# A change to a kernel

A Trainium2 kernel in raw Bass. Each change is traced through the code before it is run; then its result is given, and at the end why.

## The inputs

From the reference program:

~~~python
kernel_name = 'mk_gnn_preln_d4_gnn_r64_4d29ee'
~~~

The reference program's inputs, by name, type and shape:

~~~text
x: float32 [100000, 64]
src: int32 [50000]
dst: int32 [50000]
edge_type_8: int32 [50000]
edge_weight: float32 [50000]
L0_gnn_W_self0: float32 [64, 64]
L0_gnn_W_neigh0: float32 [64, 64]
L0_gnn_b0: float32 [64]
L0_gnn_W_self1: float32 [64, 64]
L0_gnn_W_neigh1: float32 [64, 64]
L0_gnn_b1: float32 [64]
L2_gnn_weight: float32 [8, 64, 64]
L2_gnn_self_loop_w: float32 [64, 64]
~~~

## The kernel

This version passes the check below.

~~~python
import concourse.bass as bass
import numpy as np
from concourse import mybir
from contextlib import ExitStack
N, D, E, REL = 100000, 64, 50000, 8
C, K, U = 4, 3, 4
BLK, CAP, W = 128 * C, 128 * K, C * D
NB = -(-N // BLK)
NROWS = (NB + 1) * BLK
T = -(-E // 128)
CH = 14
T = -(-T // (2 * CH)) * 2 * CH
LEAD = 3
SMAX = NB + E // CAP
ITERS = -(-SMAX // U)
SROOM = (ITERS + 1) * U
J = -(-SROOM // 128)
PW = 5
TRASH = SROOM * CAP
TROWS = TRASH + 256
PC = 16
NP = NB * BLK // (128 * PC)
EPS = 1e-5
ROUND = float(3 << 22)
fp32, i32, bf16 = mybir.dt.float32, mybir.dt.int32, mybir.dt.bfloat16
ALU, ACT, AX = mybir.AluOpType, mybir.ActivationFunctionType, mybir.AxisListType
assert TROWS * PW % 128 == 0 and NB * BLK % (128 * PC) == 0 and 128 * T - E <= 256 and NB + 1 >= 128
def tensors(nc, ctx):
    def sb(name, shape, dt=fp32):
        return ctx.enter_context(nc.sbuf_tensor(name, shape, dt))
    def ps(name, shape):
        return ctx.enter_context(nc.psum_tensor(name, shape, fp32))
    sems = []
    def clear():
        nc.clear_and_free_semaphores(sems)
        nc.all_engine_barrier()
    ctx.callback(clear)
    def sem(name):
        sems.append(nc.alloc_semaphore(name))
        return sems[-1]
    return sb, ps, sem
def place_edges(nc, io, keepers):
    with ExitStack() as ctx:
        sb, ps, sem = tensors(nc, ctx)
        iota, ident, eps = keepers["iota"], keepers["ident"], keepers["eps"]
        keep, fresh, ids, iters = keepers["keep"], keepers["fresh"], keepers["ids"], keepers["iters"]
        iota_i = sb("iota_i", [128, NB + 1], i32)
        pidx_i = sb("pidx_i", [128, J], i32)
        pidx = sb("pidx", [128, J])
        tri, ones = sb("tri", [128, 128]), sb("ones", [128, NB + 1])
        raw = [sb("dst_raw", [128, T], i32), sb("src_raw", [128, T], i32)]
        typ, wgt = sb("typ", [128, T], i32), sb("wgt", [128, T])
        tmp_i = sb("tmp_i", [128, 3, T], i32)
        blk = [sb(f"blk{a}", [128, T]) for a in range(2)]
        load = [sb(f"load{a}", [128, T, PW]) for a in range(2)]
        cur = [sb(f"cur{a}", [128, NB + 1]) for a in range(2)]
        pos = [sb(f"pos{a}", [128, T]) for a in range(2)]
        junk = [sb(f"junk{a}", [128, NB + 1]) for a in range(2)]
        nst, start = sb("nst", [128, NB]), sb("start", [128, NB])
        scan = [sb(f"scan{k}", [128, NB]) for k in range(2)]
        cols = sb("cols", [128, 3, J])
        diag = sb("diag", [128, 3 * J, 128])
        it_i = sb("it_i", [128, 1], i32)
        nothing = sb("nothing", [128, TROWS * PW // 128])
        ring_load = sb("ring_load", [128, 2, CH, PW])
        ring_pos = sb("ring_pos", [128, 2, CH], i32)
        px, pc_, psq, ph = (sb(n, [128, 2, PC, D]) for n in ("px", "pxc", "psq", "ph"))
        pst = sb("pst", [128, 2, 4, PC])
        tot = [ps(f"tot{a}", [128, 512]) for a in range(2)]
        rows = [ps(f"rows{k}", [128, 512]) for k in range(J)]
        iota_made, loaded, filled = sem("iota_made"), sem("edges_loaded"), sem("tables_filled")
        fill_made, order = sem("fill_made"), sem("vector_order")
        hist, hist_done = [sem(f"hist{a}") for a in range(2)], sem("hist_done")
        tot_done, diag_done, rows_done = sem("tot_done"), sem("diag_done"), sem("rows_done")
        ranked = [sem(f"ranked{a}") for a in range(2)]
        ring_made, ring_sent = [sem(f"ring_made{k}") for k in range(2)], [sem(f"ring_sent{k}") for k in range(2)]
        slot_taken = sem("slot_taken")
        x_in = [sem(f"x_in{k}") for k in range(2)]
        h_out = [sem(f"h_out{k}") for k in range(2)]
        centred, squared, varied, rooted, normed, pord = (sem(n) for n in ("centred", "squared", "varied", "rooted", "normed", "norm_order"))
        block = ctx.enter_context(nc.Block())
        x_v = io["x"][0:NP * PC * 128, :].rearrange("(b p c) d -> b p (c d)", p=128, c=PC)
        h_v = io["H0"][0:NP * PC * 128, :].rearrange("(b p c) d -> b p (c d)", p=128, c=PC)
        @block.sync
        def _(sp):
            for raw_t, name in zip((*raw, typ, wgt), ("dst", "src", "etype", "ew")):
                sp.dma_start(raw_t[:, :], io[name].rearrange("(p t) -> p t", t=T)).then_inc(loaded, 16)
            sp.wait_ge(fill_made, 2)
            for a in range(2):
                sp.dma_start(io["tab"][a].rearrange("(p r) w -> p (r w)", p=128), nothing[:, :]).then_inc(filled, 16)
            def load_x(b, u, n):
                sp.dma_start(px[:, u, :, :].rearrange("p c d -> p (c d)"), x_v[b, :, :]).then_inc(x_in[u], 16)
            for b in range(2):
                load_x(b, b, 0)
            for b in range(2, NP):
                sp.wait_ge(centred, b - 1)
                load_x(b, b % 2, 0)
        @block.gpsimd
        def _(pool):
            nc.gpsimd.iota(iota_i[:, :], pattern=[[1, NB + 1]], base=0, channel_multiplier=0).then_inc(iota_made, 1)
            nc.gpsimd.iota(pidx_i[:, :], pattern=[[128, J]], base=0, channel_multiplier=1).then_inc(iota_made, 1)
            nc.gpsimd.memset(nothing[:, :], 0.0).then_inc(fill_made, 1)
            pool.wait_ge(fill_made, 1)
            nc.gpsimd.memset(nothing[:, :].rearrange("p (r w) -> p r w", w=PW)[:, :, 1:2], 1.0).then_inc(fill_made, 1)
            pool.wait_ge(filled, 32)
            def scatter(a, i):
                for u in range(2):
                    n = (T // (2 * CH)) * a + i
                    pool.wait_ge(ranked[a], (2 * i + u + 1) * CH)
                    pool.sem_inc(slot_taken, 1)
                    until(pool, ring_sent[u], n * 16 * CH)
                    nc.gpsimd.tensor_copy(ring_load[:, u, :, :].bitcast(i32),
                                          load[a][:, bass.ds((2 * i + u) * CH, CH), :].bitcast(i32)).then_inc(ring_made[u], 1)
                    nc.gpsimd.tensor_copy(ring_pos[:, u, :], pos[a][:, bass.ds((2 * i + u) * CH, CH)]).then_inc(ring_made[u], 1)
                    pool.wait_ge(ring_made[u], n * 2 + 2)
                    pool.sem_inc(slot_taken, 1)
                    for c in range(CH):
                        nc.gpsimd.indirect_dma_start(
                            out=io["tab"][a], out_offset=bass.IndirectOffsetOnAxis(ap=ring_pos[:, u, c:c + 1], axis=0),
                            in_=ring_load[:, u, c, :], in_offset=None).then_inc(ring_sent[u], 16)
            scatter(0, 0)
            for a in range(2):
                with pool.Fori(1 - a, T // (2 * CH)) as i:
                    scatter(a, i)
            for u in range(2):
                pool.wait_ge(ring_sent[u], 2 * (T // (2 * CH)) * 16 * CH)
        @block.tensor
        def _(pe):
            for a in range(2):
                pe.wait_ge(hist_done, a + 1)
                nc.tensor.matmul(tot[a][:, 0:NB + 1], ones[:, 0:128], cur[a][:, :], start=True, stop=True)
                nc.tensor.matmul(tot[a][:, 256:256 + NB + 1], tri[:, :], cur[a][:, :], start=True, stop=True).then_inc(tot_done, 1)
                pe.wait_ge(diag_done, a + 1)
                for f in range(3):
                    for j in range(J):
                        mm = nc.tensor.matmul(rows[j][:, f * 128:(f + 1) * 128], ones[:, 0:128], diag[:, f * J + j, :], start=True, stop=True)
                mm.then_inc(rows_done, 1)
        @block.scalar
        def _(act):
            for b in range(NP):
                u = b % 2
                act.wait_ge(centred, b + 1)
                if b >= 2:
                    act.wait_ge(varied, b - 1)
                nc.scalar.activation(psq[:, u, :, :], pc_[:, u, :, :], ACT.Square).then_inc(squared, 1)
                act.wait_ge(varied, b + 1)
                nc.scalar.activation(pst[:, u, 2, :], pst[:, u, 1, :], ACT.Sqrt, bias=eps[:, :], scale=1.0 / D).then_inc(rooted, 1)
                act.wait_ge(normed, b + 1)
                act.dma_start(h_v[b, :, :], ph[:, u, :, :].rearrange("p c d -> p (c d)")).then_inc(h_out[u], 16)
            for u in range(2):
                act.wait_ge(h_out[u], 16 * len(range(u, NP, 2)))
        @block.vector
        def _(dve):
            count = [0]
            def link(ins):
                count[0] += 1
                ins.then_inc(order, 1)
                dve.wait_ge(order, count[0])
            v = nc.vector
            v.memset(ones[:, :], 1.0)
            v.memset(eps[:, :], EPS)
            for a in range(2):
                v.memset(cur[a][:, :], 0.0).then_inc(hist[a], 1)
            dve.wait_ge(iota_made, 2)
            v.tensor_copy(iota[:, :], iota_i[:, :])
            link(v.tensor_copy(pidx[:, :], pidx_i[:, :]))
            v.tensor_scalar(tri[:, :], iota[:, 0:128], pidx[:, 0:1], None, ALU.is_gt)
            v.tensor_scalar(ident[:, :], iota[:, 0:128], pidx[:, 0:1], None, ALU.is_equal)
            dve.wait_ge(loaded, 64)
            for a in range(2):
                v.tensor_scalar(tmp_i[:, 0, :], raw[a][:, :], BLK.bit_length() - 1, None, ALU.logical_shift_right)
                v.tensor_scalar(tmp_i[:, 1, :], raw[a][:, :], C.bit_length() - 1, 127, ALU.logical_shift_right, ALU.bitwise_and)
                link(v.tensor_scalar(tmp_i[:, 2, :], raw[a][:, :], C - 1, None, ALU.bitwise_and))
                v.tensor_copy(blk[a][:, :], tmp_i[:, 0, :])
                v.tensor_copy(load[a][:, :, 0].bitcast(i32), raw[1 - a][:, :])
                v.tensor_scalar(load[a][:, :, 1], tmp_i[:, 1, :], -1.0, None, ALU.mult)
                v.tensor_copy(load[a][:, :, 2], tmp_i[:, 2, :])
                v.tensor_copy(load[a][:, :, 3], typ[:, :])
                link(v.tensor_copy(load[a][:, :, 4], wgt[:, :]))
            def tally(a, col, seen):
                dve.wait_ge(hist[a], seen + 1)
                v.scalar_tensor_tensor(out=cur[a][:, :], in0=iota[:, :], scalar=blk[a][:, bass.ds(col, 1)], in1=cur[a][:, :],
                                       op0=ALU.is_equal, op1=ALU.add).then_inc(hist[a], 1)
            def rank(a, col):
                dve.wait_ge(hist[a], T + 1 + col)
                v.scalar_tensor_tensor(out=junk[a][:, :], in0=iota[:, :], scalar=blk[a][:, bass.ds(col, 1)], in1=cur[a][:, :],
                                       op0=ALU.is_equal, op1=ALU.mult, accum_out=pos[a][:, bass.ds(col, 1)]).then_inc(ranked[a], 1)
            def starts(a):
                dve.wait_ge(tot_done, a + 1)
                link(v.tensor_scalar(nst[:, :], tot[a][:, 0:NB], 1.0 / CAP, 0.5 - 0.5 / CAP, ALU.mult, ALU.add))
                link(v.tensor_scalar(nst[:, :], nst[:, :], ROUND, ROUND, ALU.add, ALU.subtract))
                link(v.tensor_scalar(nst[:, :], nst[:, :], 1.0, None, ALU.max))
                link(v.tensor_copy(scan[0][:, :], nst[:, :]))
                s, k = 1, 0
                while s < NB:
                    v.tensor_copy(scan[1 - k][:, 0:s], scan[k][:, 0:s])
                    link(v.tensor_tensor(scan[1 - k][:, s:NB], scan[k][:, s:NB], scan[k][:, 0:NB - s], ALU.add))
                    s, k = 2 * s, 1 - k
                end = scan[k]
                link(v.tensor_tensor(start[:, :], end[:, :], nst[:, :], ALU.subtract))
                link(v.tensor_scalar(cur[a][:, 0:NB], start[:, :], float(CAP), None, ALU.mult))
                v.tensor_tensor(cur[a][:, 0:NB], cur[a][:, 0:NB], tot[a][:, 256:256 + NB], ALU.add)
                v.tensor_scalar(cur[a][:, NB:NB + 1], tot[a][:, 256 + NB:257 + NB], float(TRASH), None, ALU.add)
                for j in range(J):
                    for f, (row, op) in enumerate(((start, ALU.is_le), (start, ALU.is_equal), (end, ALU.is_equal))):
                        if f == 2:
                            link(v.tensor_scalar(pst[:, 0, 0, j:j + 1], pidx[:, j:j + 1], 1.0, None, ALU.add))
                        link(v.scalar_tensor_tensor(out=junk[0][:, 0:NB], in0=row[:, :], scalar=(pst[:, 0, 0, j:j + 1] if f == 2 else pidx[:, j:j + 1]),
                                                    in1=ones[:, 0:NB], op0=op, op1=ALU.mult, accum_out=cols[:, f, j:j + 1]))
                link(v.tensor_scalar(cols[:, 1, :], cols[:, 1, :], -1.0, 1.0, ALU.mult, ALU.add))
                link(v.tensor_scalar(cols[:, 0, :], cols[:, 0, :], 1.0, None, ALU.subtract))
                link(v.scalar_tensor_tensor(out=cols[:, 2, :], in0=cols[:, 0, :], scalar=float(-NB), in1=cols[:, 2, :], op0=ALU.add, op1=ALU.mult))
                link(v.tensor_scalar(cols[:, 2, :], cols[:, 2, :], float(NB), None, ALU.add))
                if a == 1:
                    dve.wait_ge(rows_done, 1)
                for f in range(3):
                    for j in range(J):
                        dg = v.tensor_scalar(diag[:, f * J + j, :], ident[:, :], cols[:, f, j:j + 1], None, ALU.mult)
                        if (f, j) == (2, J - 1):
                            dg.then_inc(diag_done, 1)
                link(v.tensor_copy(it_i[:, :], end[:, NB - 1:NB]))
                link(v.tensor_scalar(it_i[:, :], it_i[:, :], U - 1, None, ALU.add))
                link(v.tensor_scalar(iters[a][:, :], it_i[:, :], U.bit_length() - 1, None, ALU.logical_shift_right))
                dve.wait_ge(rows_done, a + 1)
                for j in range(J):
                    v.tensor_copy(ids[a][:, 0, j * 128:(j + 1) * 128], rows[j][:, 0:128])
                    v.tensor_copy(keep[a][:, j * 128:(j + 1) * 128], rows[j][:, 128:256])
                    v.tensor_scalar(fresh[a][:, j * 128:(j + 1) * 128], rows[j][:, 128:256], -1.0, 1.0, ALU.mult, ALU.add)
                    link(v.tensor_copy(ids[a][:, 1, j * 128:(j + 1) * 128], rows[j][:, 256:384]))
            with dve.Fori(0, T // CH) as i:
                for c in range(CH):
                    tally(0, i * CH + c, i * CH + c)
            dve.wait_ge(hist[0], T + 1)
            link(v.memset(junk[0][:, :], 0.0))
            v.memset(junk[1][:, :], 0.0).then_inc(hist_done, 1)
            starts(0)
            with dve.Fori(0, T // CH) as i:
                for c in range(CH):
                    col = i * CH + c
                    rank(0, col)
                    tally(1, col, col)
                    tally(0, col, T + col)
            dve.wait_ge(hist[1], T + 1)
            link(v.memset(junk[0][:, :], 0.0))
            v.memset(junk[1][:, :], 0.0).then_inc(hist_done, 1)
            starts(1)
            with dve.Fori(0, T // CH) as i:
                for c in range(CH):
                    col = i * CH + c
                    rank(1, col)
                    tally(1, col, T + col)
            n = 0
            def nl(ins):
                nonlocal n
                n += 1
                ins.then_inc(pord, 1)
                dve.wait_ge(pord, n)
            def last(b):
                u = b % 2
                dve.wait_ge(rooted, b + 1)
                nl(v.reciprocal(pst[:, u, 3, :], pst[:, u, 2, :]))
                if b >= 2:
                    dve.wait_ge(h_out[u], 16 * (b // 2))
                v.scalar_tensor_tensor(out=ph[:, u, :, :], in0=pc_[:, u, :, :], scalar=0.0,
                                       in1=pst[:, u, 3, :].unsqueeze(2).to_broadcast([128, PC, D]), op0=ALU.max, op1=ALU.mult).then_inc(normed, 1)
            for b in range(NP):
                u = b % 2
                dve.wait_ge(x_in[u], 16 * (b // 2 + 1))
                nl(v.tensor_reduce(pst[:, u, 0, :], px[:, u, :, :], AX.X, ALU.add))
                nl(v.tensor_scalar(pst[:, u, 0, :], pst[:, u, 0, :], -1.0 / D, None, ALU.mult))
                if b >= 2:
                    dve.wait_ge(normed, b - 1)
                v.tensor_tensor(pc_[:, u, :, :], px[:, u, :, :], pst[:, u, 0, :].unsqueeze(2).to_broadcast([128, PC, D]), ALU.add).then_inc(centred, 1)
                if b >= 1:
                    last(b - 1)
                dve.wait_ge(squared, b + 1)
                v.tensor_reduce(pst[:, u, 1, :], psq[:, u, :, :], AX.X, ALU.add).then_inc(varied, 1)
            last(NP - 1)
def until(eng, sem, count):
    if not (isinstance(count, int) and count <= 0):
        eng.wait_ge(sem, count)
def phase(nc, io, keepers, tag, a, rows_of, h_of, x_of, weights, bias, x_to, h_to,
          degrees=False, weighted=False, relational=False, norm=True):
    with ExitStack() as ctx:
        sb, ps, sem = tensors(nc, ctx)
        iota, ident, eps = keepers["iota"], keepers["ident"], keepers["eps"]
        keep, fresh, ids, iters, dinv = (keepers[n][a] for n in ("keep", "fresh", "ids", "iters", "dinv"))
        sage = bias is not None
        own = weights is not None
        lead = 4 if relational else 3
        q = lambda name: f"{tag}_{name}"
        edges = sb(q("edges"), [128, U, K, PW])
        far = sb(q("far"), [128, U, K, D])
        apart = sb(q("apart"), [128, 2, K, 128])
        place = sb(q("place"), [128, U, K, 128])
        chunk = sb(q("chunk"), [128, U, K, C])
        spread = sb(q("spread"), [128, U, K, W])
        agg = sb(q("agg"), [128, U, W])
        deg = sb(q("deg"), [128, U, C])
        mean = sb(q("mean"), [128, U, W])
        hb, xb = sb(q("hb"), [128, U, W]), sb(q("xb"), [128, U, W])
        turned = sb(q("turned"), [128, 2, 4, 128])
        xn, xc = sb(q("xn"), [128, U, W]), sb(q("xc"), [128, U, W])
        sq, hn, st = sb(q("sq"), [128, U, W]), sb(q("hn"), [128, U, W]), sb(q("st"), [128, U, 4, C])
        ps_sum = [ps(q(f"ps_sum{k}"), [128, 512]) for k in range(2)]
        ps_turn = ps(q("ps_turn"), [128, 4, 128])
        if sage:
            ps_mix = [ps(q(f"ps_mix{k}"), [128, 512]) for k in range(2)]
        if relational:
            kind = sb(q("kind"), [128, U, K, REL])
            by_kind = sb(q("by_kind"), [128, 2, K, REL * D])
            kind_turned = sb(q("kind_turned"), [128, 2, 4, 128])
            ps_kind = [ps(q(f"ps_kind{k}"), [128, 4, 128]) for k in range(2)]
            ps_msg = [ps(q(f"ps_msg{k}"), [128, 512]) for k in range(2)]
        S = lambda name: [sem(q(f"{name}{u}")) for u in range(U)]
        edges_in, far_in, block_in, stored = S("edges_in"), S("far_in"), S("block_in"), S("stored")
        placed, hot, spread_made, summed, added = S("placed"), S("hot"), S("spread_made"), S("summed"), S("added")
        meaned, product_made, mixed = S("meaned"), S("product_made"), S("mixed")
        totalled, centred, squared, varied, rooted, inverted, normed = (S(n) for n in ("totalled", "centred", "squared", "varied", "rooted", "inverted", "normed"))
        turn_made, turn_out = S("turn_made"), S("turn_out")
        distance, taken, primed = sem(q("distance")), sem(q("slot_taken")), sem(q("primed"))
        if degrees:
            counted, clamped, inverse = S("counted"), S("clamped"), S("inverse")
        if relational:
            kind_hot, kinds_made, messages = S("kind_hot"), S("kinds_made"), S("messages")
            kinds_turned, kinds_out = sem(q("kinds_turned")), sem(q("kinds_out"))
        block = ctx.enter_context(nc.Block())
        n_in = int(own) + int(x_of is not None)
        n_out = int(x_to is not None) + int(h_to is not None)
        def view(t):
            return t.rearrange("(b p c) d -> b p (c d)", p=128, c=C)
        def cd(ap):
            return ap.rearrange("p (c d) -> p c d", d=D)
        def wide(ap):
            return ap.unsqueeze(2).to_broadcast([128, C, D])
        def steps(eng, stages):
            for n in range(-lead, U):
                for stage, ahead in stages:
                    if n + ahead >= 0:
                        stage(n + ahead, (n + ahead) % U, (n + ahead) // U)
            with eng.Fori(1, eng.value_load(iters[0:1, 0:1], min_val=1, max_val=ITERS)) as i:
                for u in range(U):
                    for stage, ahead in stages:
                        stage(i * U + (u + ahead), (u + ahead) % U, i + (u + ahead) // U)
        def land(eng, sems, per_use, ahead):
            count = eng.value_load(iters[0:1, 0:1], min_val=1, max_val=ITERS)
            for u in range(U):
                eng.wait_ge(sems[u], (count + (ahead + U - 1 - u) // U) * 16 * per_use)
                eng.sem_inc(taken, 1)
        def before(u, r, back):
            return (u - back) % U, (r + 1 if u >= back else r)
        @block.sync
        def _(sp):
            def fetch(n, u, r):
                until(sp, placed[u], r)
                until(sp, spread_made[u], r)
                sp.dma_start(edges[:, u, :, :].rearrange("p k w -> p (k w)"),
                             io["tab"][a][bass.ds(n * CAP, CAP), :].rearrange("(p k) w -> p (k w)", k=K)).then_inc(edges_in[u], 16)
                b = sp.value_load(ids[0:1, 0, bass.ds(n, 1)], min_val=0, max_val=NB - 1)
                until(sp, mixed[u], r)
                for t, dst in ((h_of if own else None, hb), (x_of, xb)):
                    if t is not None:
                        sp.dma_start(dst[:, u, :], view(io[t])[bass.ds(b, 1), :, :].rearrange("b p w -> (b p) w")).then_inc(block_in[u], 16)
            steps(sp, [(fetch, lead)])
            land(sp, edges_in, 1, lead)
            land(sp, block_in, n_in, lead)
        @block.gpsimd
        def _(pool):
            def gather(n, u, r):
                until(pool, edges_in[u], r * 16 + 16)
                pool.sem_inc(taken, 1)
                until(pool, kinds_made[u] if relational else spread_made[u], r)
                pool.sem_inc(taken, 1)
                for k in range(K):
                    nc.gpsimd.indirect_dma_start(
                        out=far[:, u, k, :], out_offset=None, in_=io[rows_of][0:NB * BLK, :],
                        in_offset=bass.IndirectOffsetOnAxis(ap=edges[:, u, k, 0:1].bitcast(i32), axis=0)).then_inc(far_in[u], 16)
            steps(pool, [(gather, lead)])
            land(pool, far_in, K, lead)
        @block.tensor
        def _(pe):
            def front(n, u, r):
                until(pe, placed[u], r + 1)
                until(pe, spread_made[u], r + 1)
                v, c = before(u, r, 2)
                until(pe, added[v], c)
                p = ps_sum[u % 2]
                for k in range(K):
                    mm = nc.tensor.matmul(p[:, 0:W], place[:, u, k, :], spread[:, u, k, :], start=(k == 0), stop=(k == K - 1 and not relational))
                if relational:
                    until(pe, turn_out[u], r + 1)
                    for j in range(2):
                        mm = nc.tensor.matmul(p[:, j * 128:(j + 1) * 128], turned[:, u % 2, 2 + j, :], keepers[weights][:, 1, :],
                                              start=False, stop=False, skip_group_check=True)
                    mm = nc.tensor.matmul(p[:, 0:W], keepers["ones3"][:, :], keepers["zeros3"][:, :], start=False, stop=True)
                if degrees:
                    for k in range(K):
                        mm = nc.tensor.matmul(p[:, W:W + C], place[:, u, k, :], chunk[:, u, k, :], start=(k == 0), stop=(k == K - 1))
                mm.then_inc(summed[u], 1)
            def turn(n, u, r):
                until(pe, block_in[u], (r + 1) * 16 * n_in)
                v, c = before(u, r, 1)
                until(pe, turn_out[v], c)
                if sage:
                    until(pe, meaned[u], r + 1)
                for s, t in ((0, mean), (1, hb)) if sage else ((1, hb),):
                    for j in range(2):
                        tr = nc.tensor.transpose(ps_turn[:, 2 * s + j, :], t[:, u, j * 128:(j + 1) * 128], ident[:, :])
                tr.then_inc(turn_made[u], 1)
            def product(n, u, r):
                until(pe, turn_out[u], r + 1)
                v, c = before(u, r, 2)
                until(pe, mixed[v], c)
                for j in range(2):
                    half = ps_mix[u % 2][:, j * 128:(j + 1) * 128]
                    nc.tensor.matmul(half, keepers["ones3"][:, :], keepers[bias][:, j * 128:(j + 1) * 128], start=True, stop=False)
                    for s in range(2):
                        mm = nc.tensor.matmul(half, turned[:, u % 2, 2 * s + j, :], keepers[weights][:, s, :], start=False, stop=(s == 1))
                mm.then_inc(product_made[u], 1)
            def messages_of(n, u, r):
                def transpose(k):
                    m = n * K + k
                    if u * K + k >= 2 or not isinstance(n, int):
                        until(pe, kinds_out, m - 1)
                    for j in range(4):
                        t = nc.tensor.transpose(ps_kind[(u * K + k) % 2][:, j, :], by_kind[:, u % 2, k, j * 128:(j + 1) * 128], ident[:, :])
                    t.then_inc(kinds_turned, 1)
                def multiply(k):
                    until(pe, kinds_out, n * K + k + 1)
                    for j in range(4):
                        mm = nc.tensor.matmul(ps_msg[u % 2][:, k * D:(k + 1) * D], kind_turned[:, (u * K + k) % 2, j, :],
                                              keepers["w_rel"][:, j, :], start=(j == 0), stop=(j == 3))
                    return mm
                until(pe, kinds_made[u], r + 1)
                v, c = before(u, r, 2)
                transpose(0)
                for k in range(K):
                    if k + 1 < K:
                        transpose(k + 1)
                    if k == 0:
                        until(pe, spread_made[v], c)
                    mm = multiply(k)
                mm.then_inc(messages[u], 1)
            if relational:
                steps(pe, [(turn, 3), (front, 3), (messages_of, 4)])
            elif sage:
                steps(pe, [(front, 3), (turn, 2), (product, 2)])
            else:
                steps(pe, [(front, 3)])
        @block.scalar
        def _(act):
            def distances(n, u, r):
                until(act, edges_in[u], r * 16 + 16)
                for k in range(K):
                    d = nc.scalar.activation(apart[:, u % 2, k, :], iota[:, 0:128], ACT.Abs, bias=edges[:, u, k, 1:2])
                d.then_inc(distance, 1)
            def placing(n, u, r):
                until(act, summed[u], r)
                until(act, distance, n + 1)
                nc.scalar.activation(place[:, u, :, :], apart[:, u % 2, :, :], ACT.Relu, bias=1.0, scale=-1.0).then_inc(placed[u], 1)
            def squares(n, u, r):
                until(act, centred[u], r + 1)
                until(act, varied[u], r)
                nc.scalar.activation(sq[:, u, :], xc[:, u, :], ACT.Square).then_inc(squared[u], 1)
            def root(n, u, r):
                until(act, varied[u], r + 1)
                nc.scalar.activation(st[:, u, 2, :], st[:, u, 1, :], ACT.Sqrt, bias=eps[:, :], scale=1.0 / D).then_inc(rooted[u], 1)
            def kinds(n, u, r):
                for k in range(K):
                    until(act, kinds_turned, n * K + k + 1)
                    s = (u * K + k) % 2
                    nc.scalar.activation(kind_turned[:, s, :, :], ps_kind[s][:, :, :], ACT.Copy).then_inc(kinds_out, 1)
            def evacuate(n, u, r):
                until(act, turn_made[u], r + 1)
                if sage:
                    nc.scalar.activation(turned[:, u % 2, :, :], ps_turn[:, :, :], ACT.Copy).then_inc(turn_out[u], 1)
                else:
                    v, c = before(u, r, 2)
                    until(act, summed[v], c)
                    nc.scalar.activation(turned[:, u % 2, 2:4, :], ps_turn[:, 2:4, :], ACT.Copy, scale=fresh[:, bass.ds(n, 1)]).then_inc(turn_out[u], 1)
            def activate(n, u, r):
                until(act, product_made[u], r + 1)
                until(act, stored[u], r * 16 * n_out)
                nc.scalar.activation(hn[:, u, :], ps_mix[u % 2][:, 0:W], ACT.Relu).then_inc(mixed[u], 1)
            def store(n, u, r):
                b = act.value_load(ids[0:1, 1, bass.ds(n, 1)], min_val=0, max_val=NB)
                until(act, normed[u] if norm else mixed[u], r + 1)
                for t, src in ((x_to, xn), (h_to, hn)):
                    if t is not None:
                        act.dma_start(view(io[t])[bass.ds(b, 1), :, :].rearrange("b p w -> (b p) w"), src[:, u, :]).then_inc(stored[u], 16)
            place_edge = [(distances, 3), (placing, 3)]
            norms = [(squares, 1), (root, 0)]
            if relational:
                steps(act, [(evacuate, 3), *place_edge, *norms, (kinds, 4), (store, 0)])
            elif sage and norm:
                steps(act, [(squares, 1), *place_edge, (root, 0), (evacuate, 2), (store, 0)])
            elif sage:
                steps(act, [*place_edge, (activate, 1), (evacuate, 2), (store, 0)])
            elif norm:
                steps(act, [(squares, 1), *place_edge, (root, 0), (store, 0)])
            else:
                steps(act, [*place_edge, (store, 0)])
            land(act, stored, n_out, 0)
        @block.vector
        def _(dve):
            v = nc.vector
            def chunks(n, u, r):
                until(dve, edges_in[u], r * 16 + 16)
                until(dve, summed[u], r)
                v.tensor_tensor(chunk[:, u, :, :], edges[:, u, :, 2:3].to_broadcast([128, K, C]),
                                iota[:, 0:C].unsqueeze(1).to_broadcast([128, K, C]), ALU.is_equal).then_inc(hot[u], 1)
            def weigh(n, u, r):
                until(dve, hot[u], 2 * r + 1)
                v.tensor_tensor(chunk[:, u, :, :], chunk[:, u, :, :], edges[:, u, :, 4:5].to_broadcast([128, K, C]), ALU.mult).then_inc(hot[u], 1)
            def spreading(k):
                def stage(n, u, r):
                    if k == 0:
                        until(dve, hot[u], (2 if weighted else 1) * (r + 1))
                        if relational:
                            until(dve, messages[u], r + 1)
                        else:
                            until(dve, far_in[u], (r + 1) * 16 * K)
                    rows = ps_msg[u % 2][:, k * D:(k + 1) * D] if relational else far[:, u, k, :]
                    s = v.tensor_tensor(cd(spread[:, u, k, :]), rows.unsqueeze(1).to_broadcast([128, C, D]), wide(chunk[:, u, k, :]), ALU.mult)
                    if k == K - 1:
                        s.then_inc(spread_made[u], 1)
                return stage
            def kinds_hot(n, u, r):
                until(dve, edges_in[u], r * 16 + 16)
                v.tensor_tensor(kind[:, u, :, :], edges[:, u, :, 3:4].to_broadcast([128, K, REL]),
                                iota[:, 0:REL].unsqueeze(1).to_broadcast([128, K, REL]), ALU.is_equal).then_inc(kind_hot[u], 1)
            def kinds(k):
                def stage(n, u, r):
                    if k == 0:
                        until(dve, kind_hot[u], r + 1)
                        until(dve, far_in[u], (r + 1) * 16 * K)
                        w, c = before(u, r, 2)
                        until(dve, messages[w], c)
                    s = v.tensor_tensor(by_kind[:, u % 2, k, :].rearrange("p (r d) -> p r d", d=D), far[:, u, k, :].unsqueeze(1).to_broadcast([128, REL, D]),
                                        kind[:, u, k, :].unsqueeze(2).to_broadcast([128, REL, D]), ALU.mult)
                    if k == K - 1:
                        s.then_inc(kinds_made[u], 1)
                return stage
            def count(n, u, r):
                until(dve, summed[u], r + 1)
                w, c = before(u, r, 1)
                until(dve, counted[w], c)
                v.scalar_tensor_tensor(out=deg[:, u, :], in0=deg[:, (u - 1) % U, :], scalar=keep[:, bass.ds(n, 1)],
                                       in1=ps_sum[u % 2][:, W:W + C], op0=ALU.mult, op1=ALU.add).then_inc(counted[u], 1)
            def add_up(n, u, r):
                until(dve, summed[u], r + 1)
                w, c = before(u, r, 1)
                until(dve, added[w], c)
                v.scalar_tensor_tensor(out=agg[:, u, :], in0=agg[:, (u - 1) % U, :], scalar=keep[:, bass.ds(n, 1)],
                                       in1=ps_sum[u % 2][:, 0:W], op0=ALU.mult, op1=ALU.add).then_inc(added[u], 1)
            def clamp(n, u, r):
                until(dve, counted[u], r + 1)
                v.tensor_scalar(st[:, u, 3, :], deg[:, u, :], 1.0, None, ALU.max).then_inc(clamped[u], 1)
            def invert(n, u, r):
                until(dve, clamped[u], r + 1)
                v.reciprocal(dinv[:, bass.ds(n, 1), :], st[:, u, 3, :].unsqueeze(1)).then_inc(inverse[u], 1)
            def average(n, u, r):
                if degrees:
                    until(dve, inverse[u], r + 1)
                until(dve, added[u], r + 1)
                v.tensor_tensor(cd(mean[:, u, :]), cd(agg[:, u, :]), wide(dinv[:, bass.ds(n, 1), :].rearrange("p a c -> p (a c)")), ALU.mult).then_inc(meaned[u], 1)
            def mix(n, u, r):
                until(dve, block_in[u], (r + 1) * 16 * n_in)
                until(dve, stored[u], r * 16 * n_out)
                if sage:
                    until(dve, product_made[u], r + 1)
                else:
                    until(dve, added[u], r + 1)
                if own:
                    v.scalar_tensor_tensor(out=xn[:, u, :], in0=ps_mix[u % 2][:, 0:W] if sage else agg[:, u, :], scalar=0.0, in1=xb[:, u, :],
                                           op0=ALU.max, op1=ALU.add).then_inc(mixed[u], 1)
                else:
                    v.tensor_tensor(xn[:, u, :], agg[:, u, :], xb[:, u, :], ALU.add).then_inc(mixed[u], 1)
            def total(n, u, r):
                until(dve, mixed[u], r + 1)
                v.tensor_reduce(st[:, u, 0, :], cd(xn[:, u, :]), AX.X, ALU.add, negate=True).then_inc(totalled[u], 1)
            def centre(n, u, r):
                until(dve, totalled[u], r + 1)
                v.scalar_tensor_tensor(out=cd(xc[:, u, :]), in0=wide(st[:, u, 0, :]), scalar=1.0 / D, in1=cd(xn[:, u, :]),
                                       op0=ALU.mult, op1=ALU.add).then_inc(centred[u], 1)
            def variance(n, u, r):
                until(dve, squared[u], r + 1)
                v.tensor_reduce(st[:, u, 1, :], cd(sq[:, u, :]), AX.X, ALU.add).then_inc(varied[u], 1)
            def reciprocal(n, u, r):
                until(dve, rooted[u], r + 1)
                v.reciprocal(st[:, u, 3, :], st[:, u, 2, :]).then_inc(inverted[u], 1)
            def last(n, u, r):
                until(dve, inverted[u], r + 1)
                v.scalar_tensor_tensor(out=cd(hn[:, u, :]), in0=cd(xc[:, u, :]), scalar=0.0, in1=wide(st[:, u, 3, :]),
                                       op0=ALU.max, op1=ALU.mult).then_inc(normed[u], 1)
            v.memset(agg[:, U - 1, :], 0.0).then_inc(primed, 1)
            v.memset(deg[:, U - 1, :], 0.0).then_inc(primed, 1)
            until(dve, primed, 2)
            s0, s1, s2 = ((spreading(k), 3) for k in range(K))
            if tag == "A":
                steps(dve, [(chunks, 3), (count, 2), (add_up, 2), (clamp, 2), s0, (invert, 2), s1, (average, 2), s2])
            elif relational:
                steps(dve, [(kinds_hot, 4), (mix, 1), (chunks, 3), (total, 1), (variance, 0), (centre, 1), (add_up, 2),
                            (kinds(0), 4), (reciprocal, 0), s0, s1, (last, 0), s2, (kinds(1), 4), (kinds(2), 4)])
            elif norm:
                steps(dve, [(mix, 1), (chunks, 3), (total, 1), (variance, 0), (centre, 1), (add_up, 2), s0, (reciprocal, 0),
                            *([(average, 2)] if sage else []), s1, (last, 0), s2])
            else:
                steps(dve, [(chunks, 3), (mix, 1), *([(weigh, 3)] if weighted else []), (add_up, 2), s0, s1, s2])
def load_weights(nc, io, keepers):
    with ExitStack() as ctx:
        sb, _, sem = tensors(nc, ctx)
        cleared, loaded, parts, moved, order = (sem(n) for n in ("weights_cleared", "weights_loaded", "bias_parts", "parts_moved", "bias_order"))
        bias, part, rest = sb("bias_row", [1, 2, W]), sb("bias_part", [1, 2, 3, W], bf16), sb("bias_rest", [1, 2, W])
        pairs = (("w_sage0", "sage0"), ("w_sage1", "sage1"), ("w_self", "own"))
        block = ctx.enter_context(nc.Block())
        @block.gpsimd
        def _(pool):
            for _, dst in pairs:
                nc.gpsimd.memset(keepers[dst][:, :, :], 0.0).then_inc(cleared, 1)
        @block.sync
        def _(sp):
            sp.dma_start(bias[:, 0, :], io["b0"].unsqueeze(0)).then_inc(loaded, 16)
            sp.dma_start(bias[:, 1, :], io["b1"].unsqueeze(0)).then_inc(loaded, 16)
            sp.wait_ge(loaded, 32)
            sp.wait_ge(cleared, len(pairs))
            for name, dst in pairs:
                for half in range(2):
                    own = slice(D * half, D * half + D)
                    sp.dma_start(keepers[dst][own, :, own], io[name].rearrange("s i o -> i s o")).then_inc(loaded, 16)
            for j in range(REL // 2):
                for half in range(2):
                    sp.dma_start(keepers["w_rel"][D * half:D * half + D, j, :], io["w_rel"][2 * j + half, :, :]).then_inc(loaded, 16)
            sp.wait_ge(parts, 2)
            for b in range(2):
                for k in range(3):
                    sp.dma_start(keepers[f"b{b}"][k:k + 1, :], part[:, b, k, :]).then_inc(moved, 16)
            sp.wait_ge(loaded, 16 * (2 + 2 * len(pairs) + REL))
            sp.wait_ge(moved, 16 * 6)
        @block.vector
        def _(dve):
            v = nc.vector
            v.memset(keepers["zeros3"][:, :], 0.0)
            v.memset(keepers["ones3"][:, :], 1.0).then_inc(parts, 1)
            dve.wait_ge(loaded, 32)
            v.tensor_copy(part[:, :, 0, :], bias[:, :, :]).then_inc(order, 1)
            dve.wait_ge(order, 1)
            v.tensor_tensor(rest[:, :, :], bias[:, :, :], part[:, :, 0, :], ALU.subtract).then_inc(order, 1)
            dve.wait_ge(order, 2)
            v.tensor_copy(part[:, :, 1, :], rest[:, :, :]).then_inc(order, 1)
            dve.wait_ge(order, 3)
            v.tensor_tensor(rest[:, :, :], rest[:, :, :], part[:, :, 1, :], ALU.subtract).then_inc(order, 1)
            dve.wait_ge(order, 4)
            v.tensor_copy(part[:, :, 2, :], rest[:, :, :]).then_inc(parts, 1)
def build(nc, io):
    with ExitStack() as ctx:
        def sb(name, shape, dt=fp32):
            return ctx.enter_context(nc.sbuf_tensor(name, shape, dt))
        for name in ("H0", "H1", "X1", "H3", "X2", "H4", "X3", "H5"):
            io[name] = nc.dram_tensor(name, (NROWS, D), fp32).ap()
        io["tab"] = [nc.dram_tensor(f"placed_{a}", (TROWS, PW), fp32).ap() for a in ("dst", "src")]
        keepers = {
            "iota": sb("iota", [128, NB + 1]), "ident": sb("ident", [128, 128]), "eps": sb("eps", [128, 1]),
            "keep": [sb(f"keep{a}", [128, J * 128]) for a in range(2)],
            "fresh": [sb(f"fresh{a}", [128, J * 128]) for a in range(2)],
            "ids": [sb(f"ids{a}", [128, 2, J * 128], i32) for a in range(2)],
            "iters": [sb(f"iters{a}", [128, 1], i32) for a in range(2)],
            "dinv": [sb("dinv", [128, J * 128, C])] * 2,
            "sage0": sb("w_sage0", [128, 2, 2 * D]), "sage1": sb("w_sage1", [128, 2, 2 * D]), "own": sb("w_own", [128, 2, 2 * D]),
            "w_rel": sb("w_rel", [128, REL // 2, D]), "ones3": sb("ones3", [3, 128], bf16), "zeros3": sb("zeros3", [3, W], bf16),
            "b0": sb("b0", [3, W], bf16), "b1": sb("b1", [3, W], bf16),
        }
        load_weights(nc, io, keepers)
        place_edges(nc, io, keepers)
        phase(nc, io, keepers, "A", 0, "H0", "H0", None, "sage0", "b0", None, "H1", degrees=True, norm=False)
        phase(nc, io, keepers, "B", 0, "H1", "H1", "x", "sage1", "b1", "X1", "H3")
        phase(nc, io, keepers, "C", 1, "H3", None, "X1", None, None, "X2", "H4")
        phase(nc, io, keepers, "D", 0, "H4", "H4", "X2", "own", None, "X3", "H5", relational=True)
        phase(nc, io, keepers, "E", 0, "H5", None, "X3", None, None, "out", None, weighted=True, norm=False)
def kernel(**inputs):
    import numpy as np
    import concourse.bacc as bacc
    from concourse.bass_utils import run_bass_kernel_spmd as run
    def padded(a, n, fill):
        out = np.full((n, *a.shape[1:]), fill, a.dtype)
        out[:len(a)] = a
        return out
    g = {k: np.asarray(v) for k, v in inputs.items()}
    arrays = {
        "x": padded(g["x"], NROWS, 0),
        "dst": padded(g["dst"].astype(np.int32), 128 * T, NB * BLK),
        "src": padded(g["src"].astype(np.int32), 128 * T, NB * BLK),
        "etype": padded(g["edge_type_8"].astype(np.int32), 128 * T, 0),
        "ew": padded(g["edge_weight"], 128 * T, 0),
        "w_sage0": np.stack([g["L0_gnn_W_neigh0"], g["L0_gnn_W_self0"]]),
        "w_sage1": np.stack([g["L0_gnn_W_neigh1"], g["L0_gnn_W_self1"]]),
        "w_self": np.ascontiguousarray(np.stack([g["L2_gnn_self_loop_w"].T, g["L2_gnn_self_loop_w"].T])),
        "w_rel": g["L2_gnn_weight"],
        "b0": np.tile(g["L0_gnn_b0"], C), "b1": np.tile(g["L0_gnn_b1"], C),
    }
    nc = bacc.Bacc("TRN2", target_bir_lowering=False, num_devices=1)
    io = {n: nc.dram_tensor(f"in_{n}", a.shape, i32 if a.dtype == np.int32 else fp32, kind="ExternalInput").ap() for n, a in arrays.items()}
    io["out"] = nc.dram_tensor("out_x", (NROWS, D), fp32, kind="ExternalOutput").ap()
    build(nc, io)
    r = run(nc, [{f"in_{n}": np.ascontiguousarray(a) for n, a in arrays.items()}], core_ids=[0])
    return r.results[0]["out_x"][:N]
~~~

## The check

Each version is built for the chip and then run in the instruction-level simulator with its race detector on. The run must end, and the outputs must be finite and agree with the reference within bounds. A version can fail by a data race, a semaphore race, a deadlock, NaN or inf, wrong values, a read of memory that it has not written, or a refusal by the build. The simulator fills memory that was never written with NaN and refuses most reads of bytes that still belong to an earlier tile. The race detector takes semaphore waits and drains, with what follows from them, as order. Queue order serves between TensorE's matmuls and transposes, except in the row-tile case below; on another engine it does not order a compute instruction's write after an earlier compute instruction's read, whatever the distance. It also counts as data races, when nothing orders them, two engines on one PSUM bank and 32-partition quadrant, reads included; two matmuls from different row tiles of one tiling mode into one bank and quadrant; and two Pool instructions in which different Q7 cores both read or both write the same 16 partitions, the cores being counted from each operand's start partition. A wait on an engine's compute instruction covers its earlier compute instructions. Most reads of SBUF or PSUM bytes last written under another tensor's name are refused, padding included.

## Change 1, to the kernel above

~~~diff
--- before.py
+++ after.py
@@ -10,10 +10,10 @@
 T = -(-E // 128)
 CH = 14
 T = -(-T // (2 * CH)) * 2 * CH
-LEAD = 3
+LEAD = 6
 SMAX = NB + E // CAP
 ITERS = -(-SMAX // U)
-SROOM = (ITERS + 1) * U
+SROOM = ITERS * U + -(-LEAD // U) * U
 J = -(-SROOM // 128)
 PW = 5
 TRASH = SROOM * CAP
@@ -287,7 +287,6 @@
         keep, fresh, ids, iters, dinv = (keepers[n][a] for n in ("keep", "fresh", "ids", "iters", "dinv"))
         sage = bias is not None
         own = weights is not None
-        lead = 4 if relational else 3
         q = lambda name: f"{tag}_{name}"
         edges = sb(q("edges"), [128, U, K, PW])
         far = sb(q("far"), [128, U, K, D])
@@ -313,7 +312,7 @@
             ps_kind = [ps(q(f"ps_kind{k}"), [128, 4, 128]) for k in range(2)]
             ps_msg = [ps(q(f"ps_msg{k}"), [128, 512]) for k in range(2)]
         S = lambda name: [sem(q(f"{name}{u}")) for u in range(U)]
-        edges_in, far_in, block_in, stored = S("edges_in"), S("far_in"), S("block_in"), S("stored")
+        edges_in, far_in, own_in, x_in, stored = S("edges_in"), S("far_in"), S("own_in"), S("x_in"), S("stored")
         placed, hot, spread_made, summed, added = S("placed"), S("hot"), S("spread_made"), S("summed"), S("added")
         meaned, product_made, mixed = S("meaned"), S("product_made"), S("mixed")
         totalled, centred, squared, varied, rooted, inverted, normed = (S(n) for n in ("totalled", "centred", "squared", "varied", "rooted", "inverted", "normed"))
@@ -325,7 +324,6 @@
             kind_hot, kinds_made, messages = S("kind_hot"), S("kinds_made"), S("messages")
             kinds_turned, kinds_out = sem(q("kinds_turned")), sem(q("kinds_out"))
         block = ctx.enter_context(nc.Block())
-        n_in = int(own) + int(x_of is not None)
         n_out = int(x_to is not None) + int(h_to is not None)
         def view(t):
             return t.rearrange("(b p c) d -> b p (c d)", p=128, c=C)
@@ -334,7 +332,7 @@
         def wide(ap):
             return ap.unsqueeze(2).to_broadcast([128, C, D])
         def steps(eng, stages):
-            for n in range(-lead, U):
+            for n in range(-LEAD, U):
                 for stage, ahead in stages:
                     if n + ahead >= 0:
                         stage(n + ahead, (n + ahead) % U, (n + ahead) // U)
@@ -351,19 +349,25 @@
             return (u - back) % U, (r + 1 if u >= back else r)
         @block.sync
         def _(sp):
-            def fetch(n, u, r):
+            def fetch_edges(n, u, r):
                 until(sp, placed[u], r)
                 until(sp, spread_made[u], r)
                 sp.dma_start(edges[:, u, :, :].rearrange("p k w -> p (k w)"),
                              io["tab"][a][bass.ds(n * CAP, CAP), :].rearrange("(p k) w -> p (k w)", k=K)).then_inc(edges_in[u], 16)
-                b = sp.value_load(ids[0:1, 0, bass.ds(n, 1)], min_val=0, max_val=NB - 1)
-                until(sp, mixed[u], r)
-                for t, dst in ((h_of if own else None, hb), (x_of, xb)):
-                    if t is not None:
-                        sp.dma_start(dst[:, u, :], view(io[t])[bass.ds(b, 1), :, :].rearrange("b p w -> (b p) w")).then_inc(block_in[u], 16)
-            steps(sp, [(fetch, lead)])
-            land(sp, edges_in, 1, lead)
-            land(sp, block_in, n_in, lead)
+            def fetch_block(t, dst, arrived, used):
+                def stage(n, u, r):
+                    b = sp.value_load(ids[0:1, 0, bass.ds(n, 1)], min_val=0, max_val=NB - 1)
+                    until(sp, used[u], r)
+                    sp.dma_start(dst[:, u, :], view(io[t])[bass.ds(b, 1), :, :].rearrange("b p w -> (b p) w")).then_inc(arrived[u], 16)
+                return stage
+            own_ahead, x_ahead = 6 if relational else 5, 4
+            steps(sp, [(fetch_edges, LEAD), *([(fetch_block(h_of, hb, own_in, turn_out), own_ahead)] if own else []),
+                       *([(fetch_block(x_of, xb, x_in, mixed), x_ahead)] if x_of else [])])
+            land(sp, edges_in, 1, LEAD)
+            if own:
+                land(sp, own_in, 1, own_ahead)
+            if x_of:
+                land(sp, x_in, 1, x_ahead)
         @block.gpsimd
         def _(pool):
             def gather(n, u, r):
@@ -375,8 +379,8 @@
                     nc.gpsimd.indirect_dma_start(
                         out=far[:, u, k, :], out_offset=None, in_=io[rows_of][0:NB * BLK, :],
                         in_offset=bass.IndirectOffsetOnAxis(ap=edges[:, u, k, 0:1].bitcast(i32), axis=0)).then_inc(far_in[u], 16)
-            steps(pool, [(gather, lead)])
-            land(pool, far_in, K, lead)
+            steps(pool, [(gather, LEAD)])
+            land(pool, far_in, K, LEAD)
         @block.tensor
         def _(pe):
             def front(n, u, r):
@@ -398,7 +402,7 @@
                         mm = nc.tensor.matmul(p[:, W:W + C], place[:, u, k, :], chunk[:, u, k, :], start=(k == 0), stop=(k == K - 1))
                 mm.then_inc(summed[u], 1)
             def turn(n, u, r):
-                until(pe, block_in[u], (r + 1) * 16 * n_in)
+                until(pe, own_in[u], (r + 1) * 16)
                 v, c = before(u, r, 1)
                 until(pe, turn_out[v], c)
                 if sage:
@@ -442,11 +446,11 @@
                     mm = multiply(k)
                 mm.then_inc(messages[u], 1)
             if relational:
-                steps(pe, [(turn, 3), (front, 3), (messages_of, 4)])
+                steps(pe, [(front, 4), (turn, 5), (messages_of, 5)])
             elif sage:
-                steps(pe, [(front, 3), (turn, 2), (product, 2)])
+                steps(pe, [(product, 2), (turn, 3), (front, 4)])
             else:
-                steps(pe, [(front, 3)])
+                steps(pe, [(front, 4)])
         @block.scalar
         def _(act):
             def distances(n, u, r):
@@ -488,14 +492,13 @@
                 for t, src in ((x_to, xn), (h_to, hn)):
                     if t is not None:
                         act.dma_start(view(io[t])[bass.ds(b, 1), :, :].rearrange("b p w -> (b p) w"), src[:, u, :]).then_inc(stored[u], 16)
-            place_edge = [(distances, 3), (placing, 3)]
-            norms = [(squares, 1), (root, 0)]
+            place_edge = [(distances, 4), (placing, 4)]
             if relational:
-                steps(act, [(evacuate, 3), *place_edge, *norms, (kinds, 4), (store, 0)])
+                steps(act, [(squares, 1), *place_edge, (root, 0), (evacuate, 5), (kinds, 5), (store, 0)])
             elif sage and norm:
-                steps(act, [(squares, 1), *place_edge, (root, 0), (evacuate, 2), (store, 0)])
+                steps(act, [(squares, 1), *place_edge, (root, 0), (evacuate, 3), (store, 0)])
             elif sage:
-                steps(act, [*place_edge, (activate, 1), (evacuate, 2), (store, 0)])
+                steps(act, [(activate, 1), *place_edge, (evacuate, 3), (store, 0)])
             elif norm:
                 steps(act, [(squares, 1), *place_edge, (root, 0), (store, 0)])
             else:
@@ -565,7 +568,7 @@
                 until(dve, added[u], r + 1)
                 v.tensor_tensor(cd(mean[:, u, :]), cd(agg[:, u, :]), wide(dinv[:, bass.ds(n, 1), :].rearrange("p a c -> p (a c)")), ALU.mult).then_inc(meaned[u], 1)
             def mix(n, u, r):
-                until(dve, block_in[u], (r + 1) * 16 * n_in)
+                until(dve, x_in[u], (r + 1) * 16)
                 until(dve, stored[u], r * 16 * n_out)
                 if sage:
                     until(dve, product_made[u], r + 1)
@@ -596,17 +599,17 @@
             v.memset(agg[:, U - 1, :], 0.0).then_inc(primed, 1)
             v.memset(deg[:, U - 1, :], 0.0).then_inc(primed, 1)
             until(dve, primed, 2)
-            s0, s1, s2 = ((spreading(k), 3) for k in range(K))
-            if tag == "A":
-                steps(dve, [(chunks, 3), (count, 2), (add_up, 2), (clamp, 2), s0, (invert, 2), s1, (average, 2), s2])
+            s0, s1, s2 = ((spreading(k), 4) for k in range(K))
+            if degrees:
+                steps(dve, [(chunks, 4), (count, 3), (add_up, 3), (clamp, 3), s0, (invert, 3), s1, (average, 3), s2])
             elif relational:
-                steps(dve, [(kinds_hot, 4), (mix, 1), (chunks, 3), (total, 1), (variance, 0), (centre, 1), (add_up, 2),
-                            (kinds(0), 4), (reciprocal, 0), s0, s1, (last, 0), s2, (kinds(1), 4), (kinds(2), 4)])
+                steps(dve, [(kinds_hot, 5), (mix, 1), (chunks, 4), (total, 1), (variance, 0), (centre, 1), (add_up, 3),
+                            (kinds(0), 5), (kinds(1), 5), (kinds(2), 5), (reciprocal, 0), s0, s1, (last, 0), s2])
             elif norm:
-                steps(dve, [(mix, 1), (chunks, 3), (total, 1), (variance, 0), (centre, 1), (add_up, 2), s0, (reciprocal, 0),
-                            *([(average, 2)] if sage else []), s1, (last, 0), s2])
+                steps(dve, [(mix, 1), (chunks, 4), (total, 1), (variance, 0), (centre, 1), (add_up, 3), s0, (reciprocal, 0),
+                            *([(average, 3)] if sage else []), s1, (last, 0), s2])
             else:
-                steps(dve, [(chunks, 3), (mix, 1), *([(weigh, 3)] if weighted else []), (add_up, 2), s0, s1, s2])
+                steps(dve, [(chunks, 4), (mix, 1), *([(weigh, 4)] if weighted else []), (add_up, 3), s0, s1, s2])
 def load_weights(nc, io, keepers):
     with ExitStack() as ctx:
         sb, _, sem = tensors(nc, ctx)
~~~

### Trace

1. Hunks, in order.
- Constants: `LEAD` goes 3 to 6, and `SROOM` becomes `ITERS * U + -(-LEAD // U) * U`; this moves `TRASH`, `TROWS`, `nothing` and the table bounds.
- `lead` and `n_in` are dropped.
- `block_in` splits into `own_in` and `x_in`.
- `steps` starts at n = -6.
- sync: `fetch_edges` at 6; `hb` fetch at 5 (6 in D) gated by `turn_out`; `xb` fetch at 4 gated by `mixed`; three `land` calls.
- gather at 6.
- `turn` waits on `own_in`, `mix` on `x_in`.
- PE, act and dve stage lists are reordered, most stages one ahead further; `kinds(1)` and `kinds(2)` move before `reciprocal`.

2. Sizes. NB = 196, SMAX = 196 + 130 = 326, ITERS = 82. `SROOM` was 332 and is 336; J stays 3, so the column tables keep 384 columns. TRASH = 129024 and TROWS = 129280 = 1010·128, so the divisibility assert holds. `nothing` grows from 4990 to 5050 floats, 240 bytes per partition. The last edge item is 81·4 + 3 + 6 = 333 < 336, so `bass.ds(n * CAP, CAP)` stays below TRASH. The fill writes every row of the table, so those of items 332 to 335 are not unwritten. Their source index is 0, and `ids` row 0 saturates at NB - 1.

3. `land` counts. For c iterations, ahead 6 gives 4c + 6 items: slots 0 and 1 hold c + 2, slots 2 and 3 hold c + 1. `(ahead + U - 1 - u) // U` gives 2, 2, 1, 1. Ahead 5 gives 2, 1, 1, 1 and ahead 4 gives 1 each; both match.

4. Is `edges[u]` overwritten early? Item n waits for `placed[u]` and `spread_made[u]` at r, so item n-4 is done. Readers are distances (before placed), gather (before far_in), chunks and weigh (before spread), and `kinds_hot` (before messages, before spread in D). Every `edges_in` waiter of the old round has therefore passed before the next increment, which also excludes a semaphore race there.

5. `far[u]`: gather waits for `spread_made`, or `kinds_made` in D, the last reader in each case. `far_in` has the same waiters.

6. `hb` now waits on `turn_out[u]` at r instead of `mixed`. The only reader of `hb` is `turn`; act's evacuate increments `turn_out` after waiting on `turn_made`. Phases A, B and D all run evacuate; C and E have `own` false and no such fetch. Apart from sync's `land` at the end, `own_in` is waited on only by `turn`. `xb` is read only by `mix`, which increments `mixed` in B to E; A has no `x_of`. In A `mixed` still serves `product`. Both splits are ordered.

7. Is `turned` safe in A and B? The sage evacuate of item n waits only for `turn_made`. PE order in trip t is product(t+2), turn(t+3), front(t+4). Evacuate(t+3) overwrites the half read by product(t+1), issued in trip t-1. The Trainium skill's tensor engine page has matmuls start and complete in program order, so `turn_made` of t+3 covers that product. In D, evacuate waits for `summed` of n-2, whose front is the reader.

8. `agg` with four slots: add_up(t+3) overwrites item t-1, last read by mix(t-1) in trip t-2 (C to E). Does dve order that? add_up(t+3) waits `added` of t+2, incremented in trip t-1, covering the earlier dve instructions. `average` and `deg` use the same chain; `mean` item n is written after `summed` of n, and turn(n-4) lies earlier on PE.

9. ps_sum: front(n) waits `added` of n-2. ps_turn: turn waits `turn_out` of n-1. ps_mix: product waits `mixed` of n-2. ps_msg: messages waits `spread_made` of n-2 before its first multiply. Each is one bank, so reader and writer are separated.

10. D's special case: `if u * K + k >= 2 or not isinstance(n, int)` skips a wait at static item 4, k = 0 and 1 (m = 12, 13), and again at item 8. They need kinds_out 11 and 12. The previous item's multiply(2) waited for `n * K + k + 1` = 12 on the same PE, so it is closed; item 8 likewise by 24.

11. Deadlock in A and B, trip t. dve add_up(t+3) needs front of PE trip t-1, which needs spread(t+3) of dve trip t-1 and placed(t+3) of act trip t-1, ahead of evacuate there. PE turn(t+3) needs meaned(t+3), dve trip t; that needs add_up(t+3) and, in B, reciprocal(t). Root(t) on act follows squares(t+1), which needs centre(t+1), earlier in dve trip t; then placing(t+4), needing summed(t). Evacuate comes after root. Mix(t+1) needs product(t+1), PE trip t-1, needing turn_out(t+1) of act trip t-2. No cycle.

12. Deadlock in D, trip t. dve kinds(t+5) needs messages(t+3), PE trip t-2, and far(t+5), pool trip t-1. That gather needs kinds_made(t+1) and an edge fetch needing spread(t+1), dve trip t-3. s0(t+4) needs messages(t+4), PE trip t-1; these follow front(t+3), needing spread(t+3) in dve trip t-1, and act's kinds(t+4), act trip t-1, after evacuate(t+4). Act's trip t-1 needs dve's centre and variance of that trip, both before reciprocal and s0. So the dependencies run backwards in trips, or forwards along one trip's order. First trips: n = -5 runs turn 0, messages 0, kinds 0; n = -4 runs front 0 with spread 0. Front 0 needs turn_out 0, from act's n = -5. They start.

13. Sync order: fetch_edges(t+6) needs spread(t+2), dve trip t-2. The own fetch needs turn_out(t+1), or t+2 in D, from an earlier act trip. The x fetch needs mixed(t), dve trip t-1 (act in A is not involved). mix(t+1) consumes x from sync trip t-3. No closing loop. Tail: fetch 4c+5 needs spread 4c+1, while dve reaches 4c+3; own in D reaches 4c+5 and needs turn_out 4c+1, reached.

14. `dinv`: A writes up to item 4c+2 (invert at 3), and B reads up to 4c+2 (average at 3), with the same `iters`. No unwritten column is read.

15. Remaining buffers. `by_kind`: kinds(0) still waits messages of n-2. `kind[u]`: the edge wait implies spread, hence kinds, of n-4. `apart`: placing(n-1) waited on distance(n-1), covering placing(n-2). `xn`, `xc`, `hn`: mix waits `stored` of n-4. Semaphores in D come to about 105, below the 256 on the core, of which some are reserved. Additional `value_load` calls on sync rely on Bacc's register allocation; nothing printed shows a limit.

16. Weighing: the riskiest new access is the earlier `hb` refill, closed by `until(sp, used[u], r)` with `turn_out`, behind `turn_made`. Next is the early evacuate in step 7, closed by PE order. No fault was found; the forecast is a pass, with leftover risk in register pressure or an overlooked cycle.

Verdict before the run: it passes the check (chance of passing: 88 in 100).

### Result

The version passed the check.

## Why change 1 passed

A near version deadlocked:

~~~text
DeadlockException: Deadlock detected!
simulate(): machine quiescent with 14 timeline(s) still parked — deadlock:
  Core 0: PE waits for ACT, ACT waits for PE.
  The program has branches, so an instruction said to be still to come may never run.
  Core 0: PE is stuck at I-8008 (EventSemaphore, just before kernel.py:393): D_placed0 (Sem120) is 0 and must be >= 1. ACT I-8645 (Activation, kernel.py:464) would add 1, but comes 4 instructions after I-8639, where ACT is stuck; 2 more instructions would add to it.
  Core 
~~~

From that version to this one:

~~~diff
--- before.py
+++ after.py
@@ -495,5 +495,5 @@
             place_edge = [(distances, 4), (placing, 4)]
             if relational:
-                steps(act, [(evacuate, 5), *place_edge, (squares, 1), (root, 0), (kinds, 5), (store, 0)])
+                steps(act, [(squares, 1), *place_edge, (root, 0), (evacuate, 5), (kinds, 5), (store, 0)])
             elif sage and norm:
                 steps(act, [(squares, 1), *place_edge, (root, 0), (evacuate, 3), (store, 0)])
~~~

The easiest place to break is the relational phase. The tensor engine now runs `(front, 4), (turn, 5), (messages_of, 5)`, so front of item m precedes turn of item m+1. `front` opens with `until(pe, placed[u], r + 1)`, and `evacuate` opens with `until(act, turn_made[u], r + 1)`.

The scalar engine must therefore issue `placing` for item m before `evacuate` for item m+1. The line `(squares, 1), *place_edge, (root, 0), (evacuate, 5), (kinds, 5), (store, 0)` does that. The rule comes from the code: each engine takes its list in order, and a wait holds back whatever follows it.

The near version put `(evacuate, 5)` first. At n = -4 front of item 0 waits for `D_placed0`, which is 0. ACT, likely in evacuate of item 1, waits for a turn queued behind that front. The message fits: PE waits for `D_placed0` >= 1, and the adding ACT I-8645 stands 4 instructions after I-8639, where ACT is stuck.

The kernel before the change could put `(evacuate, 3)` first because `(turn, 3)` preceded `(front, 3)`. Placing `squares` and `root` ahead of `evacuate` is safe: they wait on `centre` and `variance`, which stand before `(reciprocal, 0)` and `s0` on the vector engine.

On a chip. No chip run of this version is shown, and a pass in the simulator leaves that open.

The trace in hindsight. The forecast was right. The sizes (336, 129024, 1010·128), the `land` counts, the `kinds_out` counts 11, 12 and 24 and the 105 semaphores recount correctly.

Step 12 decided the relational phase but left a gap. It checks front of item 0 against `turn_out` and spread, and never sets `placed` against the order of `evacuate` and `placing`. Its "the dependencies run backwards in trips, or forwards along one trip's order" holds, yet the pair that deadlocks when swapped goes unnamed. Step 16 ranks the `hb` refill as riskiest, away from that spot.

The result settles step 15's doubt about register pressure, a guess about the builder, and step 16's doubt about an overlooked cycle.

To carry over. When a software pipeline's stage lists are reordered or given new distances, write out each engine's first trips with item numbers. For each pair of engines, check that a signal one awaits is not queued behind a wait that needs something the first engine issues only later.
